# A change to a kernel

A Trainium2 kernel in raw Bass. Each change is traced through the code before it is run; then its result is given, and at the end why.

## The inputs

From the reference program:

~~~python
kernel_name = 'mk_seq_postln_d1_jaxref_r8_cdbf9e'
_drawn_inputs = setup_inputs
def setup_inputs(seed: int=0):
    np.random.seed(seed)
    _w = jnp.asarray
    def _L0_attn_setup():
        import jax, jax.numpy as jnp
        import numpy as np
        N_HEADS = 16
        HEAD_DIM = 64
        DIM = 128
        BATCH = 2
        SEQ = 256
        key = jax.random.key(seed)
        ks = jax.random.split(key, 6)
        hd = N_HEADS * HEAD_DIM
        scale_in = 1.0 / np.sqrt(DIM)
        scale_out = 1.0 / np.sqrt(hd)
        return {'x': jax.random.normal(ks[0], (BATCH, SEQ, DIM), dtype=jnp.float32), 'Wq': jax.random.normal(ks[1], (DIM, hd), dtype=jnp.float32) * scale_in, 'Wk': jax.random.normal(ks[2], (DIM, hd), dtype=jnp.float32) * scale_in, 'Wv': jax.random.normal(ks[3], (DIM, hd), dtype=jnp.float32) * scale_in, 'Wo': jax.random.normal(ks[4], (hd, DIM), dtype=jnp.float32) * scale_out, 'bo': jnp.zeros((DIM,), dtype=jnp.float32)}
    _L0_attn_in = _L0_attn_setup()
    def _L0_ffn_setup():
        import jax, jax.numpy as jnp
        import numpy as np
        TOP_K = 2
        key = jax.random.key(seed)
        k1, k2, k3, k4 = jax.random.split(key, 4)
        B, S, H, F, E = (2, 256, 128, 352, 8)
        hidden_states = jax.random.normal(k1, (B, S, H), dtype=jnp.float32)
        wqkv = jax.random.normal(k2, (3 * E, H), dtype=jnp.float32) * 0.02
        w1 = jax.random.normal(k3, (E, 2 * F, H), dtype=jnp.float32) * 0.02
        w2 = jax.random.normal(k4, (E, H, F), dtype=jnp.float32) * 0.02
        return {'hidden_states': hidden_states, 'wqkv': wqkv, 'w1': w1, 'w2': w2}
    _L0_ffn_in = _L0_ffn_setup()
    _d = {'L0_attn_x': _L0_attn_in['x'], 'L0_attn_Wq': _L0_attn_in['Wq'], 'L0_attn_Wk': _L0_attn_in['Wk'], 'L0_attn_Wv': _L0_attn_in['Wv'], 'L0_attn_Wo': _L0_attn_in['Wo'], 'L0_attn_bo': _L0_attn_in['bo'], 'L0_ffn_wqkv': _L0_ffn_in['wqkv'], 'L0_ffn_w1': _L0_ffn_in['w1'], 'L0_ffn_w2': _L0_ffn_in['w2']}
    _x0 = _d['L0_attn_x']
    _d['L0_attn_x'] = jax.random.normal(jax.random.fold_in(jax.random.key(seed), 1), (2, 1024, 128), dtype=_x0.dtype)
    del _x0
    return _d
def setup_inputs(seed=0):
    import zlib
    import numpy as np
    out = dict(_drawn_inputs(seed))
    spreads = {'L0_attn_bo': (0.0, 0.1)}
    factors = {'L0_ffn_wqkv': 8.0, 'L0_ffn_w1': 8.0, 'L0_ffn_w2': 8.0}
    for name, (base, spread) in spreads.items():
        noise = np.random.default_rng([zlib.crc32(name.encode()), seed]).standard_normal(out[name].shape)
        drawn = base * np.exp(spread * noise) if base else spread * noise
        out[name] = jnp.asarray(drawn.astype(out[name].dtype))
    for name, factor in factors.items():
        out[name] = (out[name] * factor).astype(out[name].dtype)
    return out
~~~

## The kernel

This version passes the check below. Parts that the changes do not touch are left out, as marked.

~~~python
from contextlib import ExitStack
import concourse.bass as bass
from concourse import mybir
ALU = mybir.AluOpType
ACT = mybir.ActivationFunctionType
AX = mybir.AxisListType
F32 = mybir.dt.float32
F32R = mybir.dt.float32r
F16 = mybir.dt.float16
I32 = mybir.dt.int32
P = 128
B, S, D = 2, 1024, 128
H, HD = 16, 64
E, F = 8, 352
T = B * S // P
TB = S // P
PAIRS = B * H // 2
VW = 2 * HD + 1
EPS = 1e-5
# ... lines 20 to 27 left out
CH = 8
PCH = 2 * CH
HALF = PAIRS // 2
LEAD_S = 3
LEAD_M = 14
PRO_MISC = 9
P1_TILE = 8
# ... lines 35 to 52 stand in the diff
ROW = D + 2
NOWHERE = 1 << 20
F_CHUNKS = [(0, 128), (128, 128), (256, 96)]
def jobs_of(pp):
    def has(kind, k):
        if kind == "project":
            return pp + 2 < PAIRS
        if kind == "maxima":
            return k == 1 or pp + 1 < PAIRS
        if kind == "values":
            return pp < HALF
        return pp > 0
    own = {slot: job for slot, job in JOBS.items() if has(*job)}
    own.update({slot: job for (pair, slot), job in FRONT_JOBS.items() if pair == pp})
    left = [(slot, *own[slot]) for slot in sorted(own)]
# ... lines 68 to 73 stand in the diff
    batch, j = divmod(j, 2 * TB)
    h, i = divmod(j, TB)
    return batch * TB + i, h
class Front:
    def __init__(self, nc, ctx, y, v):
        sb = lambda name, shape, dt: ctx.enter_context(nc.sbuf_tensor(name, shape, dt))
        sem = lambda name: ctx.enter_context(nc.semaphore(name))
# ... lines 81 to 86 left out
        self.prod = first_values[:, end:end + 2 * TB * E * E].bitcast(F32).rearrange("p (t e f) -> p t e f", e=E, f=E)
        end += 2 * TB * E * E
        self.pv = first_values[:, end:end + 2 * TB * E * E].bitcast(F32).rearrange("p (t e f) -> p t e f", e=E, f=E)
        self.stats = sb("stats", [P, T, 6], F32)
        self.mv = sb("mv", [P, T, 2], F32)
        self.rstd = sb("rstd", [P, T], F32)
        self.square = sb("square", [P, T], F32)
        self.shift = sb("shift", [P, T], F32)
        self.wg = sb("wg", [P, 3 * E], F32)
        self.mixed = sb("mixed", [P, TB, 3 * E], F32)
        self.g = sb("g", [P, 8, TB, E], F32)
        self.one = sb("one", [P, 5, TB], F32)
        self.rank = sb("rank", [P, E], F32)
        self.hot = sb("hot", [P, 2, TB, E], F32)
        self.chosen = sb("chosen", [P, PAD + TB, E], F32)
        self.cum = sb("cum", [P, 2, PAD + TB, E], F32)
        self.before = sb("before", [P, P], F32)
        self.ones = sb("ones", [P, P], F32)
        self.steps128 = sb("steps128", [P, TB], F32)
        self.block_no = sb("block_no", [P, NBB], F32)
        self.below = sb("below", [P, E, E], F32)
        self.ranked = sb("ranked", [P, TB * E + E], F32)
        self.over = sb("over", [P, E, TB], F32)
        self.tally = sb("tally", [P, 3, E], F32)
        self.summed = sb("summed", [P, E, E], F32)
        self.place = sb("place", [P, TB, E], F32)
        self.picked = sb("picked", [P, 2, TB, E], F32)
        self.where = sb("where", [P, 2, TB], F32)
        self.where_i = sb("where_i", [P, B, 2, TB], I32)
        self.passed = sb("passed", [1, NBB, E], F32)
# ... lines 117 to 130 stand in the diff
        nc.gpsimd.memset(f.ones[:], 1.0).then_inc(f.s_const, 1)
    if k == 1:
        pool.wait_ge(f.s_const, 1)
        nc.gpsimd.affine_select(out=f.before[:], in_=f.ones[:], compare_op=ALU.is_gt, fill=0.0, base=0,
                                pattern=[[1, P]], channel_multiplier=-1).then_inc(f.s_const, 1)
    if k == 2:
        nc.gpsimd.memset(f.below[:], 1.0).then_inc(f.s_const, 1)
    if k == 3:
        pool.wait_ge(f.s_const, 3)
        nc.gpsimd.affine_select(out=f.below[:], in_=f.below[:], compare_op=ALU.is_gt, fill=0.0, base=0,
                                pattern=[[1, E], [-1, E]], channel_multiplier=0).then_inc(f.s_const, 1)
    if k == 4:
        nc.gpsimd.iota(f.steps128[:], pattern=[[P, TB]], base=0, channel_multiplier=0,
                       allow_small_or_imprecise_dtypes=True).then_inc(f.s_const, 1)
    if k == 5:
        nc.gpsimd.iota(f.block_no[:], pattern=[[1, NBB]], base=0, channel_multiplier=0,
                       allow_small_or_imprecise_dtypes=True).then_inc(f.s_const, 1)
    if k == 6:
        nc.gpsimd.iota(f.rank[:], pattern=[[-1, E]], base=E, channel_multiplier=0,
                       allow_small_or_imprecise_dtypes=True).then_inc(f.s_const, 1)
    if k == 7:
        nc.gpsimd.memset(f.chosen[:, 0:PAD, :], 0.0).then_inc(f.s_const, 1)
    if k == 8:
        nc.gpsimd.memset(f.cum[:, :, 0:PAD, :], 0.0).then_inc(f.s_const, 1)
def row_ids(nc, f, b, done):
    for k in range(2):
        nc.gpsimd.iota(f.rows[b][:, k, :, D:D + 1].rearrange("p t c -> p (t c)").bitcast(I32), pattern=[[2 * P, TB]],
# ... lines 158 to 290 stand in the diff
    return mm
def front_rank(nc, f, out):
    nc.tensor.matmul(out[:, 0:TB * E], f.before[:], f.chosen[:, PAD:, :].rearrange("p t e -> p (t e)"),
                     start=True, stop=False)
    nc.tensor.matmul(out[:, 0:TB * E], f.ones[:], f.cum[:, 0, PAD - 1:PAD + TB - 1, :].rearrange("p t e -> p (t e)"),
# ... lines 296 to 302 stand in the diff
    f = mem["front"]
    with ExitStack() as ctx:
        sb = lambda name, shape, dt: ctx.enter_context(nc.sbuf_tensor(name, shape, dt))
        sem = lambda name: ctx.enter_context(nc.semaphore(name))
        bo = sb("bo", [P, D], F32)
# ... lines 308 to 332 left out
        sps = ctx.enter_context(nc.psum_tensor("sps", [P, 2, 1024], F32))
# ... lines 334 to 353 left out
        s_scores, s_maxmm, s_misc, s_pv = sem("s_scores"), sem("s_maxmm"), sem("s_misc"), sem("s_pv")
        s_exp, s_hi = sem("s_exp"), sem("s_hi")
        s_mx, s_used, s_oevac = sem("s_mx"), sem("s_used"), sem("s_oevac")
# ... lines 357 to 407 left out
        def _(pe):
            def scores(pp, a, c, n):
                par = pp % 2
                half, kk = divmod(c, CH // 2)
# ... lines 412 to 456 left out
            def turn_maxima(a, job, items):
                pe.wait_ge(s_mx, items)
                pe.wait_ge(s_used, job)
                nc.tensor.transpose(misc[0:TB, 0:P], mx[:, a, :], mem["ident"][:]).then_inc(s_misc, 1)
            def turn_output(par, half, job, units):
                pe.wait_ge(s_oevac, units)
                pe.wait_ge(s_used, job)
                for q in range(4):
                    mm = nc.tensor.transpose(misc[:, q * P:(q + 1) * P], mem["ao"][:, par, 4 * half + q, :],
# ... lines 466 to 472 stand in the diff
                mm.then_inc(s_misc, 1)
            def project_output(par, job, loads):
                pe.wait_ge(s_wo, loads)
                pe.wait_ge(s_used, job)
# ... lines 477 to 480 left out
            def values(pp, a, c, n):
                batch, it = divmod(pp, HALF)
                half, kk = divmod(c, CH // 2)
# ... lines 484 to 529 left out
            for pp in range(PAIRS):
                par = pp % 2
                jobs, job = jobs_of(pp), first_job(pp)
                for s in range(PCH):
# ... lines 534 to 540 left out
                    if s in jobs:
                        kind, k, number = jobs[s]
# ... lines 543 to 549 left out
                        if kind == "project":
                            pe.wait_ge(s_used, j)
                            project(pp + 2, k, misc[:]).then_inc(s_misc, 1)
                        if kind == "values":
                            pe.wait_ge(s_used, j)
                            values_of(value, misc[:]).then_inc(s_misc, 1)
                            value += 1
                        if kind == "turnx":
                            turn_tokens(k, j)
                        if kind == "mix":
                            pe.wait_ge(f.s_wg, 16)
                            pe.wait_ge(s_used, j)
# ... lines 562 to 568 stand in the diff
        def _(act):
            def exps(n):
# ... lines 571 to 574 left out
            def send_max(par, a, jobs, sent):
                act.wait_ge(s_used, jobs)
# ... lines 577 to 593 left out
            def early_high_values(j):
# ... lines 595 to 597 left out
                src = sps[:, j // 2 % 2, j % 2 * 512:(j % 2 + 1) * 512]
# ... lines 599 to 629 left out
            for pp in range(PAIRS):
                par = pp % 2
                jobs, job = jobs_of(pp), first_job(pp)
                for s in range(PCH):
                    kind, k, number = jobs.get(s - 1, (None, 0, 0))
# ... lines 635 to 638 left out
                    kind, k, number = jobs.get(s, (None, 0, 0))
# ... lines 640 to 650 left out
        def _(pool):
            def low_parts(n):
                pool.wait_ge(s_exp, n + 1)
                nc.gpsimd.tensor_tensor(pl[:, n % 4, :], p32[:, n % 4, :], ph[:, n % 4, :],
                                        ALU.subtract).then_inc(s_subp, 1)
# ... lines 656 to 667 left out
            def early_low_values(j):
                t, h = value_tile(j)
                rows = v[:, t, h * H // 2:(h + 1) * H // 2, :]
# ... lines 671 to 675 left out
            nc.gpsimd.tensor_scalar(w32[:], w_raw[2], scales[:, 3:4], None, ALU.mult).then_inc(s_wv32, 1)
            pool.wait_ge(s_whi, 3)
            pool.wait_ge(s_wv32, 1)
            nc.gpsimd.tensor_tensor(w_lo[:, 2, :], w32[:], w_hi[:, 2, :], ALU.subtract).then_inc(s_wvlo, 1)
            for j in range(PRO_V):
                early_low_values(j)
                if j < FRONT_CONSTANTS:
                    front_constant(nc, pool, f, j)
                if j == FRONT_CONSTANTS:
                    row_ids(nc, f, 0, mem["s_ids"])
            pool.wait_ge(s_x, 16)
# ... lines 687 to 694 stand in the diff
                pp, i = divmod(item, PCH)
                dve.wait_ge(s_maxmm, item + 1)
                nc.vector.tensor_reduce(mx[:, i // TB, i % TB:i % TB + 1], mps[:], AX.X, ALU.max).then_inc(s_mx, 1)
            def low_values(j):
                t, h = value_tile(j)
                rows = v[:, t, h * H // 2:(h + 1) * H // 2, :]
                dve.wait_ge(s_vhi, j + 1)
                nc.vector.scalar_tensor_tensor(
                    out=rows[:, :, HD + 1:VW], in0=misc[:].rearrange("p (h c) -> p h c", c=HD), scalar=V_UNIT,
                    in1=rows[:, :, 0:HD], op0=ALU.mult, op1=ALU.subtract)\
                    .then_inc(s_used, 1)
# ... lines 706 to 717 left out
            def add_output(pp, half, job):
                dve.wait_ge(s_misc, job + 1)
                tiles = slice(pp // HALF * TB + 4 * half, pp // HALF * TB + 4 * half + 4)
# ... lines 721 to 783 left out
            for pp in range(PAIRS):
                par = pp % 2
                jobs, job = jobs_of(pp), first_job(pp)
                for s in range(PCH):
# ... lines 788 to 791 left out
                    kind, k, number = jobs.get(s - 1, (None, 0, 0)) if s else late
# ... lines 793 to 801 left out
                    if kind == "add" and s not in jobs:
                        add_output(pp - 1, k, job + number)
                    if kind == "project":
                        rest_of_piece(k, 4 * pp + 9 + k)
                    if kind == "values" and not (s == 0 and s in jobs):
                        low_values(value)
# ... lines 808 to 815 stand in the diff
def mixture(nc, io, mem):
    f = mem["front"]
    YB = 16
    FINAL = NBB + 8
    PARTS = 8 + REFINED
    with ExitStack() as ctx:
        sb = lambda name, shape, dt: ctx.enter_context(nc.sbuf_tensor(name, shape, dt))
        sem = lambda name: ctx.enter_context(nc.semaphore(name))
# ... lines 824 to 838 left out
        back = sb("back", [P, T, 2, D], F32)
        bank = ctx.enter_context(nc.psum_tensor("bank", [P, 8, 512], F32))
# ... lines 841 to 845 left out
        heT_bank, y_bank, rank_bank = bank[:, 4, 0:3 * P], bank[:, 5, 0:D], bank[:, 3, 0:TB * E + E]
# ... lines 847 to 857 left out
        s_ready, s_final, s_out = sem("s_ready"), sem("s_final"), sem("s_out")
# ... lines 859 to 894 left out
        def _(pe):
            for half in range(2):
                for q in range(4):
                    tr = nc.tensor.transpose(bank[:, half, q * P:(q + 1) * P], mem["ao"][:, 1, 4 * half + q, :],
                                             mem["ident"][:])
                tr.then_inc(s_ao, 1)
            for half in range(2):
                pe.wait_ge(s_aoT, half + 1)
                for q in range(4):
                    mm = nc.tensor.matmul(bank[:, 3 + half, q * D:(q + 1) * D], aoT[:, half, q * P:(q + 1) * P],
# ... lines 905 to 911 stand in the diff
            pe.wait_ge(f.s_wg, 16)
            for half in range(2):
# ... lines 914 to 920 stand in the diff
                if i >= 2:
                    pe.wait_ge(s_xlo, i - 1)
                nc.tensor.transpose(x_of(i), xb[:, i % NBB, 0:D], mem["ident"][:]).then_inc(s_xt, 1)
# ... lines 924 to 941 left out
            def down(i, owner_of):
# ... lines 943 to 945 left out
                for c, (off, n) in enumerate(F_CHUNKS):
                    w = w2[0:n, bass.ds(owner_of, 1), c, :].rearrange("p e d -> p (e d)")
# ... lines 948 to 954 stand in the diff
            pe.wait_ge(s_w2, 16 * 2 * E)
            owners = {}
            for i in range(B * NBB + 2):
                if i < B * NBB:
                    owners[i] = pe.value_load(f.owner_i[0:1, i:i + 1], min_val=0, max_val=E - 1)
                    hidden(i, owners[i])
# ... lines 961 to 1017 left out
        def _(pool):
            def send_rows(b):
                for t in range(TB):
                    for slot in range(2):
                        nc.gpsimd.indirect_dma_start(
# ... lines 1023 to 1034 stand in the diff
                nc.gpsimd.indirect_dma_start(
                    io["home"][:, :], bass.IndirectOffsetOnAxis(xb[:, i % NBB, D:D + 1].bitcast(I32), 0),
                    yb[:, i % YB, :], None, bounds_check=2 * T * P - 1, oob_is_err=False).then_inc(s_gone[i % NBB], 16)
        @block.vector
        def _(dve):
# ... lines 1040 to 1051 stand in the diff
            part("statistics", 1)
# ... lines 1053 to 1061 stand in the diff
            low_weights(0)
            low_weights(1)
            dve.wait_ge(s_mixed, 1)
            part("multiply")
# ... lines 1066 to 1086 stand in the diff
                dve.wait_ge(s_xhi, i + 1)
                nc.vector.tensor_tensor(x_lo[:, i % 2, :], x_of(i), x_hi[:, i % 2, :], ALU.subtract).then_inc(s_xlo, 1)
            def gated(i):
# ... lines 1090 to 1092 left out
                nc.vector.tensor_tensor(he[:, i % 2, :], silu[:, i % 2, :], g_of(i), ALU.mult).then_inc(s_he, 1)
            def take_hidden(i):
                dve.wait_ge(s_het, i + 1)
                if i >= 2:
# ... lines 1097 to 1117 stand in the diff
                if i >= 1:
                    take_hidden(i - 1)
                if i < B * NBB:
                    gated(i)
                if i + 2 < B * NBB:
# ... lines 1123 to 1127 left out
def bass_transformer_layer_moe(nc, x, xT, Wq, Wk, Wv, Wo, bo, wqkvT, w1T, w2T, out):
    io = dict(x=x, xT=xT, Wq=Wq, Wk=Wk, Wv=Wv, Wo=Wo, bo=bo, wqkvT=wqkvT, w1T=w1T, w2T=w2T, out=out)
    io["sorted"] = nc.dram_tensor("sorted", [B * NBB * P, ROW], F32, kind="Internal").ap()
    io["home"] = nc.dram_tensor("home", [2 * T * P, D], F32, kind="Internal").ap()
    with ExitStack() as ctx:
        sb = lambda name, shape, dt: ctx.enter_context(nc.sbuf_tensor(name, shape, dt))
        mem = {
            "pad": sb("pad", [P, ROW], F32),
            "s_padded": ctx.enter_context(nc.semaphore("s_padded")),
# ... lines 1137 to 1142 left out
            "s_ids": ctx.enter_context(nc.semaphore("s_ids")),
# ... lines 1144 to 1148 left out
def kernel(L0_attn_x, L0_attn_Wq, L0_attn_Wk, L0_attn_Wv, L0_attn_Wo, L0_attn_bo, L0_ffn_wqkv, L0_ffn_w1, L0_ffn_w2):
# ... lines 1150 to 1153 left out
    ins = {
# ... lines 1155 to 1171 left out
~~~

## The check

Each version is built for the chip and then run in the instruction-level simulator with its race detector on. The run must end, and the outputs must be finite and agree with the reference within bounds. A version can fail by a data race, a semaphore race, a deadlock, NaN or inf, wrong values, a read of memory that it has not written, or a refusal by the build. The simulator fills memory that was never written with NaN and refuses most reads of bytes that still belong to an earlier tile.

## Change 1, to the kernel above

~~~diff
--- before.py
+++ after.py
@@ -35,18 +35,25 @@
 PRO_V = T
 JOBS = {0: ("values", 0), 1: ("maxima", 1), 2: ("project", 0), 4: ("project", 1), 6: ("project", 2), 8: ("project", 3),
         10: ("maxima", 0), 11: ("turn", 0), 12: ("add", 0), 13: ("turn", 1), 14: ("add", 1), 15: ("values", 1)}
-FRONT_JOBS = {(10, 15): ("turnx", 0), (11, 15): ("turnx", 1), (12, 15): ("mix", 0), (14, 6): ("rank", 0)}
-FRONT_VECTOR = {(9, 0): ("statistics", 0), (9, 1): ("statistics", 1), (9, 2): ("statistics", 2), (9, 6): ("spread", 0),
-                (9, 10): ("spread", 1), (9, 11): ("root", 0), (9, 14): ("root", 1),
-                (10, 0): ("root", 2), (10, 1): ("root", 3), (10, 2): ("apply", 0), (10, 6): ("apply", 1),
-                (10, 10): ("apply", 2), (10, 11): ("rows", 0), (10, 14): ("rows", 1), (11, 1): ("rows", 2),
-                (11, 6): ("rows", 3),
-                (13, 1): ("multiply", 0), (13, 2): ("top", 0), (13, 6): ("subtract", 0),
-                (13, 10): ("values", 0), (13, 11): ("sums", 0), (13, 14): ("sums", 1), (14, 0): ("logits", 0),
-                (14, 1): ("choose", 0), (14, 2): ("choose", 1), (14, 3): ("choose", 2), (14, 5): ("count", 0),
-                (14, 9): ("weights", 0), (14, 10): ("weights", 1), (14, 11): ("places", 0), (14, 14): ("places", 1),
-                (15, 0): ("places", 2), (15, 1): ("owners", 0), (15, 2): ("owners", 1)}
-FRONT_SCALAR = {(13, 8): "products", (14, 2): "logits"}
+FRONT_JOBS = {(10, 15): ("turnx", 0), (11, 15): ("turnx", 1), (12, 15): ("mix", 0), (14, 15): ("rank", 0)}
+FRONT_WORK = (("vector", 9, 0, "statistics", 0), ("vector", 9, 1, "statistics", 1), ("vector", 9, 2, "statistics", 2),
+              ("vector", 9, 6, "spread", 0), ("vector", 9, 10, "spread", 1),
+              ("pool", 9, 14, "widen", 0), ("vector", 9, 14, "halve", 0),
+              ("pool", 10, 1, "root", 0), ("pool", 10, 1, "root", 1), ("pool", 10, 2, "root", 2), ("pool", 10, 3, "root", 3),
+              ("pool", 10, 4, "apply", 0), ("pool", 10, 5, "apply", 1), ("pool", 10, 6, "apply", 2), ("pool", 10, 7, "apply", 3),
+              ("pool", 10, 8, "rows", 0), ("pool", 10, 10, "rows", 1), ("pool", 10, 12, "rows", 2), ("pool", 10, 14, "rows", 3),
+              ("pool", 13, 4, "multiply", 0), ("vector", 13, 6, "top", 0), ("pool", 13, 10, "subtract", 0),
+              ("vector", 13, 10, "sums", 0), ("vector", 13, 11, "invert", 0), ("pool", 13, 12, "values", 0),
+              ("vector", 13, 14, "sums", 1), ("pool", 14, 2, "ratio", 0), ("vector", 14, 1, "best", 0),
+              ("pool", 14, 5, "margin", 0), ("pool", 14, 5, "match", 0), ("vector", 14, 5, "first", 0),
+              ("pool", 14, 9, "match", 1), ("vector", 14, 8, "second", 0), ("pool", 14, 12, "match", 2),
+              ("vector", 14, 11, "first", 1), ("pool", 14, 15, "match", 3), ("pool", 14, 15, "count", 0),
+              ("pool", 15, 0, "share", 0), ("vector", 15, 1, "total", 0), ("pool", 15, 4, "share", 1),
+              ("vector", 15, 4, "weight", 0), ("pool", 15, 5, "over", 0), ("vector", 15, 5, "tally", 0),
+              ("pool", 15, 8, "summed", 0), ("vector", 15, 7, "tally", 1), ("pool", 15, 11, "place", 0),
+              ("vector", 15, 10, "where", 0), ("pool", 15, 14, "where", 1), ("pool", 15, 14, "passed", 0),
+              ("vector", 15, 13, "owner", 0), ("pool", 15, 15, "owner", 1))
+FRONT_SCALAR = {(13, 9): "products", (14, 4): "logits"}
 PIECES = ((0, 3), (3, 6), (6, 8))
 PAD = 4
 NBB = T + E - 1
@@ -68,6 +75,10 @@
     return {slot: (kind, k, number) for number, (slot, kind, k) in enumerate(left)}
 def first_job(pp):
     return PRO_MISC + sum(len(jobs_of(i)) for i in range(pp))
+def front_job(kind, k):
+    for (pair, slot), job in FRONT_JOBS.items():
+        if job == (kind, k):
+            return first_job(pair) + jobs_of(pair)[slot][2]
 def projected(pp):
     return first_job(pp) + 1 + max(number for kind, _, number in jobs_of(pp).values() if kind == "project")
 def value_tile(j):
@@ -117,14 +128,27 @@
         self.owner = sb("owner", [1, NBB], F32)
         self.owner_i = sb("owner_i", [1, B * NBB], I32)
         self.rows = [sb("rows0", [P, 2, TB, ROW], F32)]
-        self.s_chain, self.s_wg, self.s_w1, self.s_const = sem("s_chain"), sem("s_wg"), sem("s_w1"), sem("s_const")
-        self.s_normed, self.s_shift, self.s_gexp = sem("s_normed"), sem("s_shift"), sem("s_gexp")
-        self.s_cum, self.s_where, self.s_owner = sem("s_cum"), sem("s_where"), sem("s_owner")
-        self.steps = 0
-    def then(self, dve, ins):
-        self.steps += 1
-        ins.then_inc(self.s_chain, 1)
-        dve.wait_ge(self.s_chain, self.steps)
+        self.s_wg, self.s_w1, self.s_const, self.s_gexp = sem("s_wg"), sem("s_w1"), sem("s_const"), sem("s_gexp")
+        self.s_chain = {"vector": sem("s_vector_chain"), "pool": sem("s_pool_chain")}
+        self.s_part = [{"vector": sem("s_vector_part"), "pool": sem("s_pool_part")}, {"vector": sem("s_late_part")}]
+        self.steps = {"vector": 0, "pool": 0}
+    def then(self, engine, name, ins):
+        self.steps[name] += 1
+        ins.then_inc(self.s_chain[name], 1)
+        engine.wait_ge(self.s_chain[name], self.steps[name])
+    def number(self, kind, k):
+        return [work[3:] for work in FRONT_WORK].index((kind, k))
+    def parts_before(self, b, name, number):
+        return sum(b == 1 or work[0] == name for work in FRONT_WORK[:number])
+    def wait_before(self, engine, b, number):
+        for name, done in self.s_part[b].items():
+            before = self.parts_before(b, name, number)
+            if before:
+                engine.wait_ge(done, before)
+    def wait_part(self, engine, b, kind, k):
+        number = self.number(kind, k)
+        name = FRONT_WORK[number][0] if b == 0 else "vector"
+        engine.wait_ge(self.s_part[b][name], self.parts_before(b, name, number + 1))
 FRONT_CONSTANTS = 9
 def front_constant(nc, pool, f, k):
     if k == 0:
@@ -158,133 +182,152 @@
                        base=2 * S * b + k, channel_multiplier=2).then_inc(done, 1)
 HALF_ONE = 0x5F3759DF
 REFINED = 3
-def root_of(nc, dve, f, tiles, step):
+def root_of(nc, unit, then, f, tiles, step):
     variance, root, square = f.mv[:, tiles, 1], f.rstd[:, tiles], f.square[:, tiles]
     if step == 0:
-        f.then(dve, nc.vector.tensor_scalar(variance, variance, EPS, None, ALU.add))
-        f.then(dve, nc.vector.tensor_scalar(square.bitcast(I32), f.mv[:].bitcast(I32)[:, tiles, 1], 1, None,
-                                            ALU.logical_shift_right))
-        f.then(dve, nc.vector.tensor_scalar(root.bitcast(I32), square.bitcast(I32), -1.0, float(HALF_ONE), ALU.mult,
-                                            ALU.add))
-    if step > 0:
-        f.then(dve, nc.vector.tensor_tensor(square, root, root, ALU.mult))
-        f.then(dve, nc.vector.scalar_tensor_tensor(out=square, in0=square, scalar=-0.5, in1=variance, op0=ALU.mult,
-                                                   op1=ALU.mult))
-        f.then(dve, nc.vector.scalar_tensor_tensor(out=root, in0=square, scalar=1.5, in1=root, op0=ALU.add,
-                                                   op1=ALU.mult))
-def shift_of(nc, f, tiles):
-    return nc.vector.scalar_tensor_tensor(out=f.shift[:, tiles], in0=f.mv[:, tiles, 0], scalar=-1.0,
-                                          in1=f.rstd[:, tiles], op0=ALU.mult, op1=ALU.mult)
-def statistics_of(nc, dve, f, tiles):
+        return unit.tensor_scalar(root.bitcast(I32), square.bitcast(I32), -1.0, float(HALF_ONE), ALU.mult, ALU.add)
+    then(unit.tensor_tensor(square, root, root, ALU.mult))
+    then(unit.tensor_tensor(square, square, variance, ALU.mult))
+    then(unit.tensor_scalar(square, square, -0.5, 1.5, ALU.mult, ALU.add))
+    return unit.tensor_tensor(root, root, square, ALU.mult)
+def halve_of(nc, f, tiles):
+    return nc.vector.tensor_scalar(f.square[:, tiles].bitcast(I32), f.mv[:].bitcast(I32)[:, tiles, 1], 1, None,
+                                   ALU.logical_shift_right)
+def shift_of(nc, unit, then, f, tiles):
+    then(unit.tensor_tensor(f.shift[:, tiles], f.mv[:, tiles, 0], f.rstd[:, tiles], ALU.mult))
+    return unit.tensor_scalar(f.shift[:, tiles], f.shift[:, tiles], -1.0, None, ALU.mult)
+def statistics_of(nc, f, tiles):
     for t in tiles:
         ins = nc.vector.bn_stats(f.stats[:, t, :], f.y[:, t, :])
-    f.then(dve, ins)
-def spread_of(nc, dve, f, tiles):
+    return ins
+def spread_of(nc, f, tiles):
     for t in tiles:
         ins = nc.vector.bn_aggr(f.mv[:, t, :], f.stats[:, t, :])
-    f.then(dve, ins)
-def front_part(nc, dve, f, b, kind, k):
+    return ins
+def front_part(nc, engine, name, f, b, kind, k):
+    unit = nc.vector if name == "vector" else nc.gpsimd
+    then = lambda ins: f.then(engine, name, ins)
     tiles = slice(b * TB, (b + 1) * TB)
     full = [P, TB, E, E]
     across = lambda x: x.unsqueeze(3).broadcast_to(full)
     along = lambda x: x.unsqueeze(2).broadcast_to(full)
     each = lambda x: x.unsqueeze(2).broadcast_to([P, x.shape[1], E])
+    both = lambda x: x.unsqueeze(1).broadcast_to([P, 2, TB, E])
     ranks = f.rank[:].unsqueeze(1).broadcast_to([P, TB, E])
     g, one, hot, prod = f.g, f.one, f.hot, f.prod
-    def largest(logits, top, first, hot_of, scratch):
-        f.then(dve, nc.vector.tensor_tensor(scratch, logits, each(top), ALU.is_equal))
-        f.then(dve, nc.vector.tensor_tensor(scratch, scratch, ranks, ALU.mult))
-        f.then(dve, nc.vector.tensor_reduce(first, scratch, AX.X, ALU.max))
-        f.then(dve, nc.vector.tensor_tensor(hot_of, ranks, each(first), ALU.is_equal))
+    def compared(out, left, right, op):
+        if name == "vector":
+            return unit.tensor_tensor(out, left, right, op)
+        then(unit.tensor_tensor(out, left, right, ALU.subtract))
+        return unit.tensor_scalar(out, out, 0.0, None, op)
+    f.wait_before(engine, b, f.number(kind, k))
     if kind == "statistics":
-        statistics_of(nc, dve, f, range(b * TB + PIECES[k][0], b * TB + PIECES[k][1]))
+        last = statistics_of(nc, f, range(b * TB + PIECES[k][0], b * TB + PIECES[k][1]))
     if kind == "spread":
-        spread_of(nc, dve, f, range(b * TB + 4 * k, b * TB + 4 * k + 4))
+        last = spread_of(nc, f, range(b * TB + 4 * k, b * TB + 4 * k + 4))
+    if kind == "widen":
+        last = unit.tensor_scalar(f.mv[:, tiles, 1], f.mv[:, tiles, 1], EPS, None, ALU.add)
+    if kind == "halve":
+        last = halve_of(nc, f, tiles)
     if kind == "root":
-        root_of(nc, dve, f, tiles, k)
+        last = root_of(nc, unit, then, f, tiles, k)
         if k == REFINED:
-            f.then(dve, shift_of(nc, f, tiles))
+            then(last)
+            last = shift_of(nc, unit, then, f, tiles)
     if kind == "apply":
-        for t in range(b * TB + PIECES[k][0], b * TB + PIECES[k][1]):
-            ins = nc.vector.tensor_scalar(f.y[:, t, :], f.y[:, t, :], f.rstd[:, t:t + 1], f.shift[:, t:t + 1],
-                                          ALU.mult, ALU.add)
-        ins.then_inc(f.s_normed, 1)
+        for t in range(b * TB + 2 * k, b * TB + 2 * k + 2):
+            last = unit.tensor_scalar(f.y[:, t, :], f.y[:, t, :], f.rstd[:, t:t + 1], f.shift[:, t:t + 1],
+                                      ALU.mult, ALU.add)
     if kind == "rows":
         slot, half = divmod(k, 2)
-        if k == 0:
-            dve.wait_ge(f.s_normed, 3 * b + 3)
-        nc.vector.tensor_copy(f.rows[b][:, slot, 4 * half:4 * half + 4, 0:D],
-                              f.y[:, b * TB + 4 * half:b * TB + 4 * half + 4, :])
+        last = unit.tensor_copy(f.rows[b][:, slot, 4 * half:4 * half + 4, 0:D],
+                                f.y[:, b * TB + 4 * half:b * TB + 4 * half + 4, :])
     if kind == "multiply":
-        f.then(dve, nc.vector.tensor_tensor(prod, across(f.mixed[:, :, 0:E]), along(f.mixed[:, :, E:2 * E]), ALU.mult))
+        last = unit.tensor_tensor(prod, across(f.mixed[:, :, 0:E]), along(f.mixed[:, :, E:2 * E]), ALU.mult)
     if kind == "top":
-        f.then(dve, nc.vector.tensor_reduce(g[:, 0], prod, AX.X, ALU.max))
+        last = unit.tensor_reduce(g[:, 0], prod, AX.X, ALU.max)
     if kind == "subtract":
-        nc.vector.tensor_tensor(prod, prod, across(g[:, 0]), ALU.subtract).then_inc(f.s_shift, 1)
+        last = unit.tensor_tensor(prod, prod, across(g[:, 0]), ALU.subtract)
     if kind == "values":
-        dve.wait_ge(f.s_gexp, 2 * b + 1)
-        f.then(dve, nc.vector.tensor_tensor(f.pv, prod, along(f.mixed[:, :, 2 * E:3 * E]), ALU.mult))
+        engine.wait_ge(f.s_gexp, 2 * b + 1)
+        last = unit.tensor_tensor(f.pv, prod, along(f.mixed[:, :, 2 * E:3 * E]), ALU.mult)
     if kind == "sums":
-        f.then(dve, nc.vector.tensor_reduce(g[:, 1 + k], f.pv if k else prod, AX.X, ALU.add))
-    if kind == "logits":
-        f.then(dve, nc.vector.reciprocal(g[:, 3], g[:, 1]))
-        f.then(dve, nc.vector.tensor_tensor(g[:, 3], g[:, 2], g[:, 3], ALU.mult))
-        f.then(dve, nc.vector.tensor_reduce(one[:, 0], g[:, 3], AX.X, ALU.max))
-        nc.vector.tensor_tensor(g[:, 4], g[:, 3], each(one[:, 0]), ALU.subtract).then_inc(f.s_shift, 1)
-    if kind == "choose" and k == 0:
-        dve.wait_ge(f.s_const, FRONT_CONSTANTS)
-        largest(g[:, 3], one[:, 0, :], one[:, 1, :], hot[:, 0], g[:, 6])
-    if kind == "choose" and k == 1:
-        f.then(dve, nc.vector.scalar_tensor_tensor(out=g[:, 7], in0=hot[:, 0], scalar=-3e38, in1=g[:, 3],
-                                                   op0=ALU.mult, op1=ALU.add))
-        f.then(dve, nc.vector.tensor_reduce(one[:, 2, :], g[:, 7], AX.X, ALU.max))
-    if kind == "choose" and k == 2:
-        largest(g[:, 7], one[:, 2, :], one[:, 3, :], hot[:, 1], g[:, 6])
+        engine.wait_ge(f.s_gexp, 2 * b + 1)
+        last = unit.tensor_reduce(g[:, 1 + k], f.pv if k else prod, AX.X, ALU.add)
+    if kind == "invert":
+        last = unit.reciprocal(g[:, 3], g[:, 1])
+    if kind == "ratio":
+        last = unit.tensor_tensor(g[:, 3], g[:, 2], g[:, 3], ALU.mult)
+    if kind == "best":
+        last = unit.tensor_reduce(one[:, 0], g[:, 3], AX.X, ALU.max)
+    if kind == "margin":
+        last = unit.tensor_tensor(g[:, 4], g[:, 3], each(one[:, 0]), ALU.subtract)
+    if kind == "match":
+        engine.wait_ge(f.s_const, FRONT_CONSTANTS)
+        logits, top, first = (g[:, 3], one[:, 0], one[:, 1]) if k < 2 else (g[:, 7], one[:, 2], one[:, 3])
+        if k in (0, 2):
+            then(compared(g[:, 6], logits, each(top), ALU.is_equal))
+            last = unit.tensor_tensor(g[:, 6], g[:, 6], ranks, ALU.mult)
+        else:
+            last = compared(hot[:, k // 2], ranks, each(first), ALU.is_equal)
+        if k == 1:
+            then(last)
+            then(unit.tensor_scalar(g[:, 7], hot[:, 0], -3e38, None, ALU.mult))
+            last = unit.tensor_tensor(g[:, 7], g[:, 7], g[:, 3], ALU.add)
+    if kind == "first":
+        last = unit.tensor_reduce(one[:, 1 + 2 * k], g[:, 6], AX.X, ALU.max)
+    if kind == "second":
+        last = unit.tensor_reduce(one[:, 2], g[:, 7], AX.X, ALU.max)
     if kind == "count":
-        f.then(dve, nc.vector.tensor_tensor(f.chosen[:, PAD:, :], hot[:, 0], hot[:, 1], ALU.add))
+        then(unit.tensor_tensor(f.chosen[:, PAD:, :], hot[:, 0], hot[:, 1], ALU.add))
         src = f.chosen[:]
         for n, d in enumerate((1, 2, 4)):
             dst = f.cum[:, n % 2]
-            ins = nc.vector.tensor_tensor(dst[:, PAD:, :], src[:, PAD:, :], src[:, PAD - d:PAD + TB - d, :], ALU.add)
+            last = unit.tensor_tensor(dst[:, PAD:, :], src[:, PAD:, :], src[:, PAD - d:PAD + TB - d, :], ALU.add)
             if n < 2:
-                f.then(dve, ins)
+                then(last)
             src = dst
-        ins.then_inc(f.s_cum, 1)
-    if kind == "weights" and k == 0:
-        dve.wait_ge(f.s_gexp, 2 * b + 2)
-        f.then(dve, nc.vector.tensor_tensor(g[:, 6], g[:, 4], f.chosen[:, PAD:, :], ALU.mult))
-        f.then(dve, nc.vector.tensor_reduce(one[:, 4, :], g[:, 6], AX.X, ALU.add))
-        f.then(dve, nc.vector.reciprocal(one[:, 3, :], one[:, 4, :]))
-        f.then(dve, nc.vector.tensor_tensor(g[:, 7], g[:, 6], each(one[:, 3, :]), ALU.mult))
-    if kind == "weights" and k == 1:
-        f.then(dve, nc.vector.tensor_tensor(f.picked[:], hot[:], g[:, 7].unsqueeze(1).broadcast_to([P, 2, TB, E]),
-                                            ALU.mult))
-        f.then(dve, nc.vector.tensor_reduce(f.rows[b][:, :, :, D + 1], f.picked[:], AX.X, ALU.add))
-    if kind == "places" and k == 0:
+    if kind == "share" and k == 0:
+        engine.wait_ge(f.s_gexp, 2 * b + 2)
+        last = unit.tensor_tensor(g[:, 6], g[:, 4], f.chosen[:, PAD:, :], ALU.mult)
+    if kind == "total":
+        then(unit.tensor_reduce(one[:, 4], g[:, 6], AX.X, ALU.add))
+        last = unit.reciprocal(one[:, 3], one[:, 4])
+    if kind == "share" and k == 1:
+        then(unit.tensor_tensor(g[:, 7], g[:, 6], each(one[:, 3]), ALU.mult))
+        last = unit.tensor_tensor(f.picked[:], hot[:], both(g[:, 7]), ALU.mult)
+    if kind == "weight":
+        last = unit.tensor_reduce(f.rows[b][:, :, :, D + 1], f.picked[:], AX.X, ALU.add)
+    if kind == "over":
         totals = f.ranked[:, TB * E:TB * E + E]
-        f.then(dve, nc.vector.tensor_tensor(f.over[:], totals.unsqueeze(2).broadcast_to([P, E, TB]),
-                                            f.steps128[:].unsqueeze(1).broadcast_to([P, E, TB]), ALU.is_gt))
-        f.then(dve, nc.vector.tensor_reduce(f.tally[:, 0], f.over[:], AX.X, ALU.add))
-        f.then(dve, nc.vector.tensor_tensor(f.summed[:], f.below[:], f.tally[:, 0].unsqueeze(1).broadcast_to([P, E, E]),
-                                            ALU.mult))
-        f.then(dve, nc.vector.tensor_reduce(f.tally[:, 1], f.summed[:], AX.X, ALU.add))
-    if kind == "places" and k == 1:
-        f.then(dve, nc.vector.scalar_tensor_tensor(
-            out=f.place[:], in0=f.tally[:, 1].unsqueeze(1).broadcast_to([P, TB, E]), scalar=float(P),
-            in1=f.ranked[:, 0:TB * E].rearrange("p (t e) -> p t e", e=E), op0=ALU.mult, op1=ALU.add))
-        f.then(dve, nc.vector.tensor_tensor(f.picked[:], hot[:], f.place[:].unsqueeze(1).broadcast_to([P, 2, TB, E]),
-                                            ALU.mult))
-    if kind == "places" and k == 2:
-        f.then(dve, nc.vector.tensor_reduce(f.where[:], f.picked[:], AX.X, ALU.add))
-        nc.vector.tensor_scalar(f.where_i[:, b], f.where[:], float(b * NBB * P), None, ALU.add).then_inc(f.s_where, 1)
-    if kind == "owners" and k == 0:
-        f.then(dve, nc.vector.tensor_tensor(f.tally[:, 2], f.tally[:, 0], f.tally[:, 1], ALU.add))
-        f.then(dve, nc.vector.tensor_tensor(f.passed[:], f.block_no[0:1, :].unsqueeze(2).broadcast_to([1, NBB, E]),
-                                            f.tally[0:1, 2].unsqueeze(1).broadcast_to([1, NBB, E]), ALU.is_ge))
-    if kind == "owners" and k == 1:
-        f.then(dve, nc.vector.tensor_reduce(f.owner[:], f.passed[:], AX.X, ALU.add))
-        nc.vector.tensor_scalar(f.owner_i[:, b * NBB:(b + 1) * NBB], f.owner[:], float(E - 1), None,
-                                ALU.min).then_inc(f.s_owner, 1)
+        last = compared(f.over[:], totals.unsqueeze(2).broadcast_to([P, E, TB]),
+                        f.steps128[:].unsqueeze(1).broadcast_to([P, E, TB]), ALU.is_gt)
+    if kind == "tally":
+        last = unit.tensor_reduce(f.tally[:, k], f.summed[:] if k else f.over[:], AX.X, ALU.add)
+    if kind == "summed":
+        last = unit.tensor_tensor(f.summed[:], f.below[:], f.tally[:, 0].unsqueeze(1).broadcast_to([P, E, E]), ALU.mult)
+    if kind == "place":
+        then(unit.tensor_scalar(f.tally[:, 2], f.tally[:, 1], float(P), None, ALU.mult))
+        then(unit.tensor_tensor(f.place[:], f.tally[:, 2].unsqueeze(1).broadcast_to([P, TB, E]),
+                                f.ranked[:, 0:TB * E].rearrange("p (t e) -> p t e", e=E), ALU.add))
+        last = unit.tensor_tensor(f.picked[:], hot[:], both(f.place[:]), ALU.mult)
+    if kind == "where" and k == 0:
+        last = unit.tensor_reduce(f.where[:], f.picked[:], AX.X, ALU.add)
+    if kind == "where" and k == 1:
+        last = unit.tensor_scalar(f.where_i[:, b], f.where[:], float(b * NBB * P), None, ALU.add)
+    if kind == "passed":
+        then(unit.tensor_tensor(f.tally[:, 2], f.tally[:, 0], f.tally[:, 1], ALU.add))
+        last = compared(f.passed[:], f.block_no[0:1, :].unsqueeze(2).broadcast_to([1, NBB, E]),
+                        f.tally[0:1, 2].unsqueeze(1).broadcast_to([1, NBB, E]), ALU.is_ge)
+    if kind == "owner" and k == 0:
+        last = unit.tensor_reduce(f.owner[:], f.passed[:], AX.X, ALU.add)
+    if kind == "owner" and k == 1:
+        last = unit.tensor_scalar(f.owner_i[:, b * NBB:(b + 1) * NBB], f.owner[:], float(E - 1), None, ALU.min)
+    last.then_inc(f.s_part[b][name], 1)
+def front_at(nc, engine, name, f, pp, s):
+    for on, pair, step, kind, k in FRONT_WORK:
+        if (on, pair, step) == (name, pp, s):
+            front_part(nc, engine, name, f, 0, kind, k)
 def front_mix(nc, f, out, tiles):
     for i in tiles:
         mm = nc.tensor.matmul(out[:, i * 3 * E:(i + 1) * 3 * E], f.x1T[:, i * P:(i + 1) * P], f.wg[:], start=True, stop=True)
@@ -296,7 +339,7 @@
                      start=False, stop=True)
     return nc.tensor.matmul(out[:, TB * E:TB * E + E], f.ones[:], f.cum[:, 0, PAD + TB - 1, :], start=True, stop=True)
 def front_exp(nc, act, f, b, kind):
-    act.wait_ge(f.s_shift, 2 * b + (1 if kind == "products" else 2))
+    f.wait_part(act, b, "subtract" if kind == "products" else "margin", 0)
     part = f.prod if kind == "products" else f.g[:, 4]
     nc.scalar.activation(part, part, ACT.Exp).then_inc(f.s_gexp, 1)
 def attention(nc, io, mem):
@@ -466,7 +509,7 @@
                                              mem["ident"][:])
                 mm.then_inc(s_misc, 1)
             def turn_tokens(half, job):
-                pe.wait_ge(f.s_normed, 2 + half)
+                f.wait_part(pe, 0, "apply", 2 * half + 1)
                 pe.wait_ge(s_used, job)
                 for q in range(4):
                     mm = nc.tensor.transpose(misc[:, q * P:(q + 1) * P], mem["y"][:, 4 * half + q, :], mem["ident"][:])
@@ -562,7 +605,7 @@
                             front_mix(nc, f, misc, range(TB)).then_inc(s_misc, 1)
                         if kind == "rank":
                             pe.wait_ge(f.s_const, FRONT_CONSTANTS)
-                            pe.wait_ge(f.s_cum, 1)
+                            f.wait_part(pe, 0, "count", 0)
                             pe.wait_ge(s_used, j)
                             front_rank(nc, f, misc).then_inc(s_misc, 1)
         @block.scalar
@@ -687,8 +730,14 @@
             pool.wait_ge(s_bo, 16)
             nc.gpsimd.tensor_tensor(mem["y"][:], mem["y"][:], bo[:].unsqueeze(1).broadcast_to([P, T, D]),
                                     ALU.add).then_inc(s_xbo, 1)
-            for n in range(PAIRS * PCH):
-                low_parts(n)
+            for pp in range(PAIRS):
+                for s in range(PCH):
+                    low_parts(PCH * pp + s)
+                    if (pp, s) == (13, 4):
+                        pool.wait_ge(s_used, front_job("mix", 0) + 1)
+                    if (pp, s) == (15, 5):
+                        pool.wait_ge(s_used, front_job("rank", 0) + 1)
+                    front_at(nc, pool, "pool", f, pp, s)
         @block.vector
         def _(dve):
             def reduce_max(item):
@@ -808,8 +857,7 @@
                         value += 1
                     if kind in ("turnx", "mix", "rank"):
                         take_front(kind, k, job + number)
-                    if (pp, s) in FRONT_VECTOR:
-                        front_part(nc, dve, f, 0, *FRONT_VECTOR[pp, s])
+                    front_at(nc, dve, "vector", f, pp, s)
                 late = jobs.get(PCH - 1, (None, 0, 0))
                 late = (late[0], late[1], late[2] - len(jobs))
                 normalise(par, 1, 1, 4 * pp + 3)
@@ -905,7 +953,7 @@
                                           mem["wo"][:, 1, :], start=True, stop=True)
                 mm.then_inc(s_wout, 1)
             for half in range(2):
-                pe.wait_ge(f.s_normed, 3 + 2 + half)
+                f.wait_part(pe, 1, "apply", 2 * half + 1)
                 for q in range(4):
                     tr = nc.tensor.transpose(tps[:, half, q * P:(q + 1) * P], y[:, TB + 4 * half + q, :], mem["ident"][:])
                 tr.then_inc(s_turn, 1)
@@ -914,7 +962,7 @@
                 pe.wait_ge(s_taken, half + 1)
                 mm = front_mix(nc, f, mps, range(4 * half, 4 * half + 4))
             mm.then_inc(s_mixmm, 1)
-            pe.wait_ge(f.s_cum, 2)
+            f.wait_part(pe, 1, "count", 0)
             front_rank(nc, f, rank_bank).then_inc(s_rank, 1)
             def turn_block(i):
                 pe.wait_ge(s_xb[i % NBB], 16 * (i // NBB) + 16)
@@ -948,7 +996,8 @@
                     mm = nc.tensor.matmul(y_bank, heT[0:n, i % 2, c * P:(c + 1) * P], w, start=(c == 0),
                                           stop=(c == len(F_CHUNKS) - 1))
                 mm.then_inc(s_ymm, 1)
-            pe.wait_ge(f.s_owner, 2)
+            f.wait_part(pe, 0, "owner", 1)
+            f.wait_part(pe, 1, "owner", 1)
             turn_block(0)
             turn_block(1)
             pe.wait_ge(s_wlo, E)
@@ -1023,12 +1072,13 @@
                             io["sorted"][:, :], bass.IndirectOffsetOnAxis(f.where_i[:, b, slot, t:t + 1], 0),
                             f.rows[b][:, slot, t, :], None).then_inc(s_sent[b], 16)
             pool.wait_ge(mem["s_padded"], 16)
-            pool.wait_ge(f.s_where, 1)
+            f.wait_part(pool, 0, "weight", 0)
+            f.wait_part(pool, 0, "where", 1)
             pool.wait_ge(mem["s_ids"], 2)
             send_rows(0)
             row_ids(nc, f, 1, s_ids)
             pool.wait_ge(s_ids, 2)
-            pool.wait_ge(f.s_where, 2)
+            f.wait_part(pool, 1, "where", 1)
             send_rows(1)
             for i in range(B * NBB):
                 pool.wait_ge(s_yb, i + 1)
@@ -1040,12 +1090,12 @@
             def add_output(half):
                 tiles = slice(TB + 4 * half, TB + 4 * half + 4)
                 dve.wait_ge(s_wout, half + 1)
-                f.then(dve, nc.vector.tensor_tensor(y[:, tiles, :], bank[:, 3 + half, :].rearrange(
+                f.then(dve, "vector", nc.vector.tensor_tensor(y[:, tiles, :], bank[:, 3 + half, :].rearrange(
                     "p (q d) -> p q d", q=4), y[:, tiles, :], ALU.add))
             def low_weights(e):
                 dve.wait_ge(s_whi, e + 1)
                 nc.vector.tensor_tensor(w1_lo[:, e, :], w1[:, e, :], w1_hi[:, e, :], ALU.subtract).then_inc(s_wlo, 1)
-            part = lambda kind, k=0: front_part(nc, dve, f, 1, kind, k)
+            part = lambda kind, k=0: front_part(nc, dve, "vector", f, 1, kind, k)
             add_output(0)
             part("statistics", 0)
             add_output(1)
@@ -1053,9 +1103,11 @@
             part("statistics", 2)
             part("spread", 0)
             part("spread", 1)
+            part("widen")
+            part("halve")
             for k in range(REFINED + 1):
                 part("root", k)
-            for k in range(len(PIECES)):
+            for k in range(4):
                 part("apply", k)
             for k in range(4):
                 part("rows", k)
@@ -1066,21 +1118,37 @@
             part("top")
             part("subtract")
             low_weights(2)
+            part("sums", 0)
+            part("invert")
             part("values")
-            part("sums", 0)
             part("sums", 1)
-            part("logits")
-            for k in range(3):
-                part("choose", k)
+            part("ratio")
+            part("best")
+            part("margin")
+            part("match", 0)
+            part("first", 0)
+            part("match", 1)
+            part("second")
+            part("match", 2)
+            part("first", 1)
+            part("match", 3)
             part("count")
-            part("weights", 0)
-            part("weights", 1)
+            part("share", 0)
+            part("total")
+            part("share", 1)
+            part("weight")
             dve.wait_ge(s_rank, 1)
-            f.then(dve, nc.vector.tensor_copy(f.ranked[:], rank_bank))
-            for k in range(3):
-                part("places", k)
-            part("owners", 0)
-            part("owners", 1)
+            f.then(dve, "vector", nc.vector.tensor_copy(f.ranked[:], rank_bank))
+            part("over")
+            part("tally", 0)
+            part("summed")
+            part("tally", 1)
+            part("place")
+            part("where", 0)
+            part("where", 1)
+            part("passed")
+            part("owner", 0)
+            part("owner", 1)
             for e in range(3, E):
                 low_weights(e)
             def split_block(i):
@@ -1097,21 +1165,26 @@
                     dve.wait_ge(s_ymm, i - 1)
                 nc.vector.tensor_copy(heT[:, i % 2, 0:2 * P], heT_bank[:, 0:2 * P])
                 nc.vector.tensor_copy(heT[0:F - 2 * P, i % 2, 2 * P:], heT_bank[0:F - 2 * P, 2 * P:]).then_inc(s_heT, 1)
+            then = lambda ins: f.then(dve, "vector", ins)
             def final_part(b, step):
                 if step < 4:
                     k, slot = 2 * b + step // 2, step % 2
                     group = slice(4 * k, 4 * k + 4)
                     dve.wait_ge(s_back[k], 16)
-                    f.then(dve, nc.vector.tensor_tensor(y[:, group, :], y[:, group, :], back[:, group, slot, :], ALU.add))
+                    f.then(dve, "vector", nc.vector.tensor_tensor(y[:, group, :], y[:, group, :], back[:, group, slot, :], ALU.add))
                 if step in (4, 5):
                     k = 2 * b + step - 4
-                    statistics_of(nc, dve, f, range(4 * k, 4 * k + 4))
+                    then(statistics_of(nc, f, range(4 * k, 4 * k + 4)))
                 if step == 6:
-                    spread_of(nc, dve, f, range(b * TB, (b + 1) * TB))
+                    then(spread_of(nc, f, range(b * TB, (b + 1) * TB)))
                 if step >= 7:
-                    root_of(nc, dve, f, slice(b * TB, (b + 1) * TB), step - 7)
+                    if step == 7:
+                        then(nc.vector.tensor_scalar(f.mv[:, b * TB:(b + 1) * TB, 1], f.mv[:, b * TB:(b + 1) * TB, 1],
+                                                     EPS, None, ALU.add))
+                        then(halve_of(nc, f, slice(b * TB, (b + 1) * TB)))
+                    then(root_of(nc, nc.vector, then, f, slice(b * TB, (b + 1) * TB), step - 7))
                 if step == PARTS - 1:
-                    shift_of(nc, f, slice(b * TB, (b + 1) * TB)).then_inc(s_ready, 1)
+                    shift_of(nc, nc.vector, then, f, slice(b * TB, (b + 1) * TB)).then_inc(s_ready, 1)
             split_block(0)
             split_block(1)
             for i in range(B * NBB + 1):
~~~

### Trace

1. The diff in order.
- Tables: `rank` moves from slot (14, 6) to (14, 15); `FRONT_WORK` names engine, pair, slot, kind and k; `FRONT_SCALAR` becomes (13, 9) and (14, 4).
- `front_job`: a new lookup of a job's number.
- `Front`: `s_normed`, `s_shift`, `s_cum`, `s_where`, `s_owner` and the single chain give way to per-engine chains and `s_part`.
- `root_of`, `shift_of`, `statistics_of`, `spread_of`, `front_part`: rewritten, over `mv`, `rstd`, `square`, `shift`, `y`, `rows`, `prod`, `pv`, `g`, `one`, `hot`, `chosen`, `cum`, `picked`, `over`, `tally`, `place`, `where_i`, `owner_i`.
- `front_exp`, `turn_tokens`, PE rank: new waits.
- Pool loop: front parts after `low_parts`, with two `s_used` waits. DVE loop: `front_at`.
- `mixture`: waits, order of the late parts, `final_part`.

2. Does `number` match real execution? `work[3:]` of `("vector", 9, 0, "statistics", 0)` is `("statistics", 0)`, so the lookup works. `parts_before` for b=0 counts earlier entries of one engine, so each engine must execute in list order. Vector slots run 9.0, 9.1, 9.2, 9.6, 9.10, 9.14, 13.6, 13.10, 13.11, 13.14, 14.1, 14.5, 14.8, 14.11, 15.1, 15.4, 15.5, 15.7, 15.10, 15.13. Pool slots run 9.14, 10.1 (twice), 10.2 to 10.8, 10.10, 10.12, 10.14, 13.4, 13.10, 13.12, 14.2, 14.5 (twice), 14.9, 14.12, 14.15 (twice), 15.0, 15.4, 15.5, 15.8, 15.11, 15.14 (twice), 15.15. Both ascend, and `front_at` keeps list order inside a slot.

3. What does `wait_before` order? Before each part the engine waits for every earlier list entry on both engines, its own included. Thus the list is a serial order. Example: `halve` waits pool 1 (`widen`) and vector 5; `root` 0 waits vector 6 and pool 1. Each part increments once, through `last.then_inc`. Each `s_part` semaphore has a single producer engine, and its increments are sequential, so no other increment can meet a wait.

4. Multi-instruction parts: `apply` issues two `tensor_scalar` on Pool and only the second increments. The Trainium skill's tensor engine page gives GPSIMD as strict FIFO per Q7, and its GPSIMD page says completion needs all eight cores; the second one complete on every core implies the first. The two touch different tiles. Dependent instructions inside parts go through `then`, which waits on `s_pool_chain` or `s_vector_chain`; the cross-core staleness warning is therefore met. In `root` 3, `then(last)` precedes `shift_of`, and the first shift instruction has its own `then`.

5. Reuse of scratch. `g[:, 6]`: written by `match` 0, read by `first` 0, written by `match` 2, read by `first` 1, written by `share` 0: serial. `one[:, 3]`: written by `first` 1, read by `match` 3, overwritten by `total` only after it. `tally[:, 2]`: `place`, then `passed`. `first` writes `one[:, 1 + 2 * k]`, columns 1 and 3, which `match` 1 and 3 read. `picked` is read by `weight` before `place` rewrites it. All closed by step 3.

6. ACT and its buffers: `subtract` is followed by the `Exp` on `prod`; `sums` and `values` wait `s_gexp` 2b+1. `margin` is followed by the `Exp` on `g[:, 4]`; `share` 0 waits 2b+2. Values 1, 2, 3, 4 arise in that order.

7. Data from jobs. Pool's `multiply` reads `mixed`, which the DVE takes out of `misc`. The pool waits `s_used >= front_job("mix", 0) + 1`: job j begins after `s_used >= j`, and the wait is for its evacuation. Those writes themselves are in left-out lines; `s_used` releases `misc`, so the increment must follow the copy's read. `prod` aliases `first_values`: the earlier values matmuls precede the mix matmul on PE, whose matmuls complete in order, so the same wait covers them. `over` at (15, 5) waits rank in the same way. Constants: `match` waits `s_const` 9 before any constant is used.

8. Is `rank` at (14, 15) a free slot? `JOBS[15]` is `values`, absent since 14 >= 8. The DVE takes it at (15, 0) through `late`, whose number is reduced by `len(jobs)`; adding the new `job` gives the same index. `turnx` used this path already.

9. Deadlock. Could DVE wait for a later pool step? `best` at (14, 1) needs `ratio` at pool (14, 2); `second` (14, 8) needs pool (14, 9); `first` 1 (14, 11) needs pool (14, 12); `tally` 1 (15, 7) needs (15, 8); `where` 0 (15, 10) needs (15, 11); `owner` 0 (15, 13) needs (15, 14). The offset never exceeds one. Pool step n+1 needs exp n+1, hence its scores, which `LEAD_S = 3` puts about two PE steps earlier if used as its name says. The maxima lead by `LEAD_M = 14`. No return path to the blocked DVE step appears.

10. ACT is sharper: `products` at ACT (13, 9) needs `subtract` at pool (13, 10), which first runs `low_parts` 218 and needs exp 218. `logits` at (14, 4) needs pool (14, 5). If ACT's step n had only run exps up to n, this would be a cycle. The call of `exps` is left out. Evidence for a lead: the ACT body starts with `jobs.get(s - 1, ...)`, work on PE's slot s-1; `sps` has two slots, so scores n+2 at PE step n-1 would need exp n. An ACT still short of exp n there would block itself if that job work waits. So exps appear to run ahead of the step number. It remains a risk, not a finding.

11. PE at (14, 15) waits for `count` at pool (14, 15): exp 239 needs scores issued earlier, and `match` 3 needs DVE (14, 11). No cycle shows. Pool (15, 5) waits DVE (15, 0), which comes after that rank. Fine.

12. Operand legality on Pool: every operand is SBUF; `ranked`, `mixed` are SBUF copies. Reductions, reciprocal, the shift and `bn_*` stay on Vector. `compared` replaces a two-tensor comparison with subtract and a scalar comparison. For finite fp32 the equality and ordering keep their meaning; -3e38 minus a logit stays finite. `root` 0 repeats the former int32 arithmetic. `both` gives three free dims with a zero step. The Trainium skill does not list which comparison ops Pool's scalar form takes.

13. Arithmetic: root·(1.5 − 0.5·v·root²) is the former update. Shift is −mean·rstd. `place` = tally·128 + ranked, as before.

14. Late parts: for b=1 the count is the whole list prefix, so the order must equal the list. The printed calls run statistics, spread, widen, halve, root, apply 0–3, rows, multiply, top, subtract, sums 0, invert, values, sums 1, ratio, best, margin, match/first/second, count, share, total, share, weight, over through owner 1: identical. A swap would have hung.

15. Does late `owner` 0 overwrite `f.owner` while Pool's (15, 15) reads it? `mixture` has PE read `mem["ao"]` as its first instruction without a wait, so the passing code needs the block end to order the engines; the same ordering covers this. `send_rows(0)` waits `weight` on Vector and `where` 1 on Pool, covering `rows`, `where_i`. PE waits both `owner` parts before `value_load`.

16. `final_part`: step 7 adds EPS, halves, makes the seed; steps 8–10 refine; step 10 adds the shift and signals `s_ready`. Chain counts go on in `steps["vector"]`.

17. Weighing: no fault is established. The riskiest new access is ACT's wait on a pool step one later (step 10), with its deciding call unseen; the pool's reads and writes are closed by `f.wait_before(engine, b, f.number(kind, k))`. Next is Pool's acceptance of the scalar comparisons. The forecast is a pass.

Verdict before the run: it passes the check (chance of passing: 77 in 100).

### Result

The version passed the check.

## Why change 1 passed

A near version failed with a data race:

~~~text
RaceCondition: Single-core race (core 0)
READ(mixed) without proper synchronization with prior op WRITE(mixed) which is DVE instruction #488, but this READ is only synchronized with DVE instructions through #487.
Prior Instruction I-12791 : DVE TensorCopy wait:S[s_misc]>=154 out=[dt.float32@mixed_set:[[192, 128], [1, 192]]] in=[dt.float32@misc_set:[[512, 128], [1, 192]]]  update:S[s_used]++1
Current Instruction I-11619 :  PL TensorTensor wait:S[s_pool_part]>=13 out=[dt.float32@v_set+6656:[[16512, 128], [1, 512]]] in=[dt.float32@mixed_set:[[192, 128], [24, 8], [1, 8], [0, 8]], dt.float32@mixed_set+8:[[192, 128], [24, 8], [0, 8], [1, 8]]] op=AluOpType.mult  update:S[s_pool_part]++1
~~~

From that version to this one:

~~~diff
--- before.py
+++ after.py
@@ -76,4 +76,8 @@
 def first_job(pp):
     return PRO_MISC + sum(len(jobs_of(i)) for i in range(pp))
+def front_job(kind, k):
+    for (pair, slot), job in FRONT_JOBS.items():
+        if job == (kind, k):
+            return first_job(pair) + jobs_of(pair)[slot][2]
 def projected(pp):
     return first_job(pp) + 1 + max(number for kind, _, number in jobs_of(pp).values() if kind == "project")
@@ -730,4 +734,8 @@
                 for s in range(PCH):
                     low_parts(PCH * pp + s)
+                    if (pp, s) == (13, 4):
+                        pool.wait_ge(s_used, front_job("mix", 0) + 1)
+                    if (pp, s) == (15, 5):
+                        pool.wait_ge(s_used, front_job("rank", 0) + 1)
                     front_at(nc, pool, "pool", f, pp, s)
         @block.vector
~~~

The weakest place is Pool's `multiply` at (13, 4). It reads `mixed`, which a DVE copy out of `misc` fills, and that copy is not an entry of `FRONT_WORK`. So `f.wait_before(engine, b, f.number(kind, k))` does not reach it: it asks for 13 Pool parts and 6 Vector parts, the last being `halve` at (9, 14), which DVE issues before that copy.

The near version shows this. Its TensorTensor waits `S[s_pool_part]>=13` and reads `mixed`, synchronized only through DVE #487, while the TensorCopy that writes it is #488. That copy carries `update:S[s_used]++1`.

The passing version adds `pool.wait_ge(s_used, front_job("mix", 0) + 1)`. By recount `first_job(12)` is 143 and `mix` is number 10, so the job is 153 and the wait 154, matching the copy's `wait:S[s_misc]>=154`.

The second added wait, for `ranked` (job 170, value 171), is not named by the message. There `wait_before` already asks for `weight` on Vector, which DVE issues after the rank evacuation, so that wait is likely redundant; not run.

The deciding rule comes from the message and the code: a read must be ordered after its write, for instance by a wait on a semaphore raised by its writer or by a later compute instruction of the writer's engine, and the Vector parts that `multiply` waits for all come before the copy.

On a chip. No chip run of this version is shown, and a pass in the simulator leaves that open.

The trace in hindsight. Step 7 decided it: it found that `mixed` is written by an evacuation and tied it to `front_job("mix", 0) + 1`. Step 17 is false where it says the pool's reads and writes "are closed by `f.wait_before(engine, b, f.number(kind, k))`": the near version has the same call and raced on `mixed`; the `s_used` wait closes that read.

Steps 9 and 10 rested on the left-out `exps` calls and a guess at the leads. Step 7 rested on the left-out evacuation, step 15 on the block end. The pass settles step 10's doubt about a cycle and step 12's about Pool's scalar comparisons, for this check only.

To carry over. To carry over: when work moves to another engine under a semaphore that counts a table of parts, list every input written outside that table, such as a PSUM evacuation, and check that something orders the read after that writer, such as a wait on that writer's own semaphore, or on one that a later compute instruction of its engine raises.
